# Zero-padded per-head key tiles, filled by DMA, for full-height self-attention score matmuls, with the attention output kept in the normalised-activation buffer

A Trainium2 kernel in raw Bass, reviewed for correctness before it was run.

## The reference

~~~python
import numpy as np
import jax
import jax.numpy as jnp
def _softmax(x, axis=-1):
    return jax.nn.softmax(x, axis=axis)
def _gelu(x):
    return jax.nn.gelu(x, approximate=True)
def _silu(x):
    return jax.nn.silu(x)
def _sigmoid(x):
    return jax.nn.sigmoid(x)
def _layernorm(x, axis=-1, eps=1e-05):
    m = jnp.mean(x, axis=axis, keepdims=True)
    v = jnp.var(x, axis=axis, keepdims=True)
    return (x - m) / jnp.sqrt(v + eps)
def _scatter_add(tgt, idx, src, axis=0):
    return tgt.at[idx].add(src)
def _segment_sum(src, seg, n):
    return jax.ops.segment_sum(src, seg, n)
kernel_name = 'mk_decoder_preln_d1_seqx_r8_ff6b5f'
def setup_inputs(seed: int=0):
    np.random.seed(seed)
    _w = jnp.asarray
    def _rec_inputs():
        import jax
        import jax.numpy as jnp
        _rk = jax.random.key(seed)
        x = -0.0003929 + 0.9999 * jax.random.normal(jax.random.fold_in(_rk, 1), (2, 512, 128), jnp.float32)
        _lenS = 512 - jax.random.randint(jax.random.fold_in(_rk, 7), (2,), 0, max(1, 512 // 4) + 1, jnp.int32)
        _lenS2 = 154 - jax.random.randint(jax.random.fold_in(_rk, 8), (2,), 0, max(1, 154 // 4) + 1, jnp.int32)
        _ctx_768P = jax.random.normal(jax.random.fold_in(_rk, 11), (2, 16, 96), jnp.float32)
        _ctx_768c = jax.random.dirichlet(jax.random.fold_in(_rk, 511), 0.3 * jnp.ones((16,), jnp.float32), (2, 154))
        _ctx_768t = jnp.einsum('bsk,bkd->bsd', _ctx_768c, _ctx_768P)
        _ctx_768t = _ctx_768t * jax.lax.rsqrt(jnp.mean(jnp.square(_ctx_768t)) + 1e-12) * 0.953939
        ctx_768 = -0.00055796 + 0.999787 * (_ctx_768t + 0.3 * jax.random.normal(jax.random.fold_in(_rk, 611), (2, 154, 96), jnp.float32))
        return (x, ctx_768)
    x, ctx_768 = _rec_inputs()
    def _L0_attn_setup():
        import jax, jax.numpy as jnp
        import numpy as np
        HEADS = 16
        PHI = (1.0 + np.sqrt(5.0)) / 2.0
        def phi_bias(L):
            pos = jnp.arange(L, dtype=jnp.float32) * PHI % 1.0
            dist = jnp.abs(pos[:, None] - pos[None, :])
            return jnp.log(jnp.exp(-dist) + 1e-08)
        key = jax.random.key(seed)
        k1, k2, k3, k4 = jax.random.split(key, 4)
        B, L, D = (2, 256, 128)
        x = jax.random.normal(k1, (B, L, D), dtype=jnp.float32)
        w_qkv = jax.random.normal(k2, (D, 3 * D), dtype=jnp.float32) * D ** (-0.5)
        w_proj = jax.random.normal(k3, (D, D), dtype=jnp.float32) * D ** (-0.5)
        b_proj = jax.random.normal(k4, (D,), dtype=jnp.float32) * 0.01
        return {'x': x, 'w_qkv': w_qkv, 'w_proj': w_proj, 'b_proj': b_proj}
    _L0_attn_all = _L0_attn_setup()
    _L0_attn_in = {k: v for k, v in _L0_attn_all.items() if k in ('w_qkv', 'w_proj', 'b_proj')}
    del _L0_attn_all
    def _L0_xattn_setup():
        import jax, jax.numpy as jnp
        import numpy as np
        D = 128
        L = 96
        H = 16
        EPS = 1e-05
        def layer_norm(x, g, b):
            mu = jnp.mean(x, axis=-1, keepdims=True)
            var = jnp.var(x, axis=-1, keepdims=True)
            return (x - mu) * jax.lax.rsqrt(var + EPS) * g + b
        key = jax.random.key(seed)
        ks = jax.random.split(key, 8)
        B, T, N = (4, 512, 64)
        sq = lambda d: 1.0 / np.sqrt(d)
        return {'x': jax.random.normal(ks[0], (B, T, D), jnp.float32), 'xf': jax.random.normal(ks[1], (B, N, L), jnp.float32), 'norm_g': jnp.ones((D,), jnp.float32), 'norm_b': jnp.zeros((D,), jnp.float32), 'tnorm_g': jnp.ones((L,), jnp.float32), 'tnorm_b': jnp.zeros((L,), jnp.float32), 'Wq': jax.random.normal(ks[2], (D, D), jnp.float32) * sq(D), 'bq': jnp.zeros((D,), jnp.float32), 'Wk': jax.random.normal(ks[3], (L, D), jnp.float32) * sq(L), 'bk': jnp.zeros((D,), jnp.float32), 'Wv': jax.random.normal(ks[4], (L, D), jnp.float32) * sq(L), 'bv': jnp.zeros((D,), jnp.float32)}
    _L0_xattn_all = _L0_xattn_setup()
    _L0_xattn_in = {k: v for k, v in _L0_xattn_all.items() if k in ('norm_g', 'norm_b', 'tnorm_g', 'tnorm_b', 'Wq', 'bq', 'Wk', 'bk', 'Wv', 'bv')}
    del _L0_xattn_all
    def _L0_ffn_setup():
        import jax, jax.numpy as jnp
        import numpy as np
        B, T, C, E, K, CAP, H = (8, 256, 128, 8, 2, 512, 512)
        key = jax.random.key(seed)
        ks = jax.random.split(key, 6)
        s = 0.02
        return {'x': jax.random.normal(ks[0], (B, T, C), jnp.float32), 'rw1': s * jax.random.normal(ks[1], (C, H), jnp.float32), 'rb1': jnp.zeros((H,), jnp.float32), 'rw2': s * jax.random.normal(ks[2], (H, E), jnp.float32), 'rb2': jnp.zeros((E,), jnp.float32), 'ew1': s * jax.random.normal(ks[3], (E, C, H), jnp.float32), 'eb1': jnp.zeros((E, H), jnp.float32), 'ew2': s * jax.random.normal(ks[4], (E, H, C), jnp.float32), 'eb2': jnp.zeros((E, C), jnp.float32)}
    _L0_ffn_all = _L0_ffn_setup()
    _L0_ffn_in = {k: v for k, v in _L0_ffn_all.items() if k in ('rw1', 'rb1', 'rw2', 'rb2', 'ew1', 'eb1', 'ew2', 'eb2')}
    del _L0_ffn_all
    return {'x': x, 'ctx_768': ctx_768, 'L0_attn_w_qkv': _L0_attn_in['w_qkv'], 'L0_attn_w_proj': _L0_attn_in['w_proj'], 'L0_attn_b_proj': _L0_attn_in['b_proj'], 'L0_xattn_norm_g': _L0_xattn_in['norm_g'], 'L0_xattn_norm_b': _L0_xattn_in['norm_b'], 'L0_xattn_tnorm_g': _L0_xattn_in['tnorm_g'], 'L0_xattn_tnorm_b': _L0_xattn_in['tnorm_b'], 'L0_xattn_Wq': _L0_xattn_in['Wq'], 'L0_xattn_bq': _L0_xattn_in['bq'], 'L0_xattn_Wk': _L0_xattn_in['Wk'], 'L0_xattn_bk': _L0_xattn_in['bk'], 'L0_xattn_Wv': _L0_xattn_in['Wv'], 'L0_xattn_bv': _L0_xattn_in['bv'], 'L0_ffn_rw1': _L0_ffn_in['rw1'], 'L0_ffn_rb1': _L0_ffn_in['rb1'], 'L0_ffn_rw2': _L0_ffn_in['rw2'], 'L0_ffn_rb2': _L0_ffn_in['rb2'], 'L0_ffn_ew1': _L0_ffn_in['ew1'], 'L0_ffn_eb1': _L0_ffn_in['eb1'], 'L0_ffn_ew2': _L0_ffn_in['ew2'], 'L0_ffn_eb2': _L0_ffn_in['eb2']}
def reference(x, ctx_768, L0_attn_w_qkv, L0_attn_w_proj, L0_attn_b_proj, L0_xattn_norm_g, L0_xattn_norm_b, L0_xattn_tnorm_g, L0_xattn_tnorm_b, L0_xattn_Wq, L0_xattn_bq, L0_xattn_Wk, L0_xattn_bk, L0_xattn_Wv, L0_xattn_bv, L0_ffn_rw1, L0_ffn_rb1, L0_ffn_rw2, L0_ffn_rb2, L0_ffn_ew1, L0_ffn_eb1, L0_ffn_ew2, L0_ffn_eb2):
    import jax
    import jax.numpy as jnp
    def _L0_attn_ref(x, w_qkv, w_proj, b_proj):
        import jax, jax.numpy as jnp
        import numpy as np
        HEADS = 16
        PHI = (1.0 + np.sqrt(5.0)) / 2.0
        def phi_bias(L):
            pos = jnp.arange(L, dtype=jnp.float32) * PHI % 1.0
            dist = jnp.abs(pos[:, None] - pos[None, :])
            return jnp.log(jnp.exp(-dist) + 1e-08)
        B, L, D = x.shape
        H = HEADS
        Dh = D // H
        scale = Dh ** (-0.5)
        qkv = (x @ w_qkv).reshape(B, L, 3, H, Dh)
        q = jnp.transpose(qkv[:, :, 0], (0, 2, 1, 3))
        k = jnp.transpose(qkv[:, :, 1], (0, 2, 1, 3))
        v = jnp.transpose(qkv[:, :, 2], (0, 2, 1, 3))
        attn = jnp.einsum('bhid,bhjd->bhij', q, k) * scale
        attn = attn + phi_bias(L)[None, None]
        attn = jax.nn.softmax(attn, axis=-1)
        out = jnp.einsum('bhij,bhjd->bhid', attn, v)
        out = jnp.transpose(out, (0, 2, 1, 3)).reshape(B, L, D)
        return out @ w_proj + b_proj
    def _L0_xattn_ref(x, xf, norm_g, norm_b, tnorm_g, tnorm_b, Wq, bq, Wk, bk, Wv, bv):
        import jax, jax.numpy as jnp
        import numpy as np
        D = 128
        L = 96
        H = 16
        EPS = 1e-05
        def layer_norm(x, g, b):
            mu = jnp.mean(x, axis=-1, keepdims=True)
            var = jnp.var(x, axis=-1, keepdims=True)
            return (x - mu) * jax.lax.rsqrt(var + EPS) * g + b
        B, T, _ = x.shape
        N = xf.shape[1]
        hd = D // H
        xn = layer_norm(x, norm_g, norm_b)
        xfn = layer_norm(xf, tnorm_g, tnorm_b)
        q = (xn @ Wq + bq).reshape(B, T, H, hd)
        k = (xfn @ Wk + bk).reshape(B, N, H, hd)
        v = (xfn @ Wv + bv).reshape(B, N, H, hd)
        scores = jnp.einsum('bthd,bnhd->bhtn', q, k) / jnp.sqrt(jnp.float32(hd))
        w = jax.nn.softmax(scores, axis=-1)
        y = jnp.einsum('bhtn,bnhd->bthd', w, v).reshape(B, T, D)
        return y
    def _L0_ffn_ref(x, rw1, rb1, rw2, rb2, ew1, eb1, ew2, eb2):
        import jax, jax.numpy as jnp
        import numpy as np
        B, T, C, E, K, CAP, H = (8, 256, 128, 8, 2, 512, 512)
        Bx, Tx, Cx = x.shape
        N = Bx * Tx
        logits = jax.nn.relu(x @ rw1 + rb1) @ rw2 + rb2
        vals, ids = jax.lax.top_k(logits, K)
        probs = jax.nn.softmax(vals, axis=-1)
        ids_f = ids.reshape(N * K)
        probs_f = probs.reshape(N * K)
        xr = jnp.repeat(x.reshape(N, Cx), K, axis=0)
        m = jax.nn.one_hot(ids_f, E, dtype=jnp.int32)
        pos = jnp.cumsum(m, axis=0) - 1
        pos_tok = jnp.take_along_axis(pos, ids_f[:, None], axis=1)[:, 0]
        keep = (pos_tok < CAP).astype(x.dtype)
        pos_c = jnp.clip(pos_tok, 0, CAP - 1)
        disp = jnp.zeros((E, CAP, Cx), x.dtype).at[ids_f, pos_c].add(xr * keep[:, None])
        h = jax.nn.relu(jnp.einsum('enc,ech->enh', disp, ew1) + eb1[:, None, :])
        eo = jnp.einsum('enh,ehc->enc', h, ew2) + eb2[:, None, :]
        y = eo[ids_f, pos_c] * (probs_f * keep)[:, None]
        return y.reshape(Bx, Tx, K, Cx).sum(axis=2)
    x = x + _L0_attn_ref(_layernorm(x, axis=-1), L0_attn_w_qkv, L0_attn_w_proj, L0_attn_b_proj)
    x = x + _L0_xattn_ref(_layernorm(x, axis=-1), ctx_768, L0_xattn_norm_g, L0_xattn_norm_b, L0_xattn_tnorm_g, L0_xattn_tnorm_b, L0_xattn_Wq, L0_xattn_bq, L0_xattn_Wk, L0_xattn_bk, L0_xattn_Wv, L0_xattn_bv)
    x = x + _L0_ffn_ref(_layernorm(x, axis=-1), L0_ffn_rw1, L0_ffn_rb1, L0_ffn_rw2, L0_ffn_rb2, L0_ffn_ew1, L0_ffn_eb1, L0_ffn_ew2, L0_ffn_eb2)
    return x
_drawn_inputs = setup_inputs
def setup_inputs(seed=0):
    import zlib
    import numpy as np
    out = dict(_drawn_inputs(seed))
    spreads = {'L0_xattn_norm_g': (1.0, 0.2),
     'L0_xattn_norm_b': (0.0, 0.522),
     'L0_xattn_tnorm_g': (1.0, 0.2),
     'L0_xattn_tnorm_b': (0.0, 0.1),
     'L0_xattn_bq': (0.0, 0.453),
     'L0_xattn_bk': (0.0, 0.8),
     'L0_xattn_bv': (0.0, 0.1),
     'L0_ffn_rb1': (0.0, 0.1),
     'L0_ffn_rb2': (0.0, 0.1),
     'L0_ffn_eb1': (0.0, 0.523),
     'L0_ffn_eb2': (0.0, 0.1)}
    factors = {'L0_attn_b_proj': 5.573}
    for name, (base, spread) in spreads.items():
        noise = np.random.default_rng([zlib.crc32(name.encode()), seed]).standard_normal(out[name].shape)
        drawn = base * np.exp(spread * noise) if base else spread * noise
        out[name] = jnp.asarray(drawn.astype(out[name].dtype))
    for name, factor in factors.items():
        out[name] = (out[name] * factor).astype(out[name].dtype)
    return out
~~~

## The kernel before

This version passed the check below.

Parts that the change does not touch are left out, as marked.

~~~python
from contextlib import ExitStack
import concourse.bass as bass
import numpy as np
from concourse import mybir
F32 = mybir.dt.float32
F16 = mybir.dt.float16
BF16 = mybir.dt.bfloat16
I32 = mybir.dt.int32
U32 = mybir.dt.uint32
ALU = mybir.AluOpType
ACT = mybir.ActivationFunctionType
AX = mybir.AxisListType
P = 128
B = 2
L = 512
D = 128
H = 16
DH = D // H
TT = L // P
NT = B * TT
HG = 4
G = H // HG
KC = L // P
NC = 154
CD = 96
NCB = NC - P
CW = P + 32
E = 8
F = 512
M = F // P
CAP = 512
EPS = 1e-5
SCALE = float(DH) ** -0.5
NB = 3
NS = 3
NP = 2
LIMIT = 60.0
SHIFT = 64.0
VROWS = 42
# ... lines 40 to 47 left out
def schedule():
    def attention(b):
        units = [(g, c) for g in range(G) for c in range(KC)]
        out = []
        for i, (g, c) in enumerate(units):
            out.append([("scores1", b, g, c)])
            if i > 0:
                out[-1].append(("values1", b, *units[i - 1]))
            if c == 0 and g > 0:
                out[-1].append(("out1", b, g - 1))
            if c == 1 and g > 0:
                out[-1].append(("heads1", b, g - 1))
        return out + [[("values1", b, *units[-1]), ("out1", b, G - 1)], [("heads1", b, G - 1)]]
# ... lines 61 to 83 left out
    def flat(groups):
        return [s for g in groups for s in g]
    plan = [("norm1", 0), ("turn1", 0), ("qkv", 0), ("sizes", 0)] + [("spread1", 0, g) for g in range(G)] + \
           [("flag", 0), ("guard", 0)]
    early = [[("norm1", 1)], [("vectors",)], [("turn1", 1)], [("qkv", 1)], [("context",)], [("sizes", 1)]] + \
            [[("spread1", 1, g)] for g in range(G)] + [[("flag", 1)]]
    plan += flat(weave(attention(0), early, 1))
    second = attention(1)
# ... lines 92 to 101 left out
BANKS = {
    "vectors": ["vecT"], "turn1": ["xT"], "qkv": ["q", "k", "v"], "spread1": ["sq", "sk"], "sizes": ["size"],
    "flag": ["flag"], "context": ["cT", "k2", "sk2_0", "sk2_1", "sk2_2", "sk2_3", "v2a", "v2b"],
    "heads1": ["oT"], "joined": ["aT"], "project": ["proj"], "turn2": ["x2T"], "query2": ["q2"], "spread2": ["sq2"],
# ... lines 106 to 108 left out
def build(nc, x, ctx_in, w_qkv, w_proj, wq, rw1, rw2, ew1, ew2, eb2, wkv, vectors, rows, c_bias, c_full, c_half,
# ... lines 110 to 112 left out
    for step in plan:
        for name in BANKS.get(step[0], []):
            use[(name, *step[1:])] = len(use)
    score_no = {}
    slot_no = {}
    group_no = {}
# ... lines 119 to 126 left out
    for step in plan:
# ... lines 128 to 137 left out
        if step[0] == "guard":
            scores_before[step[1]] = len(score_no)
        if step[0] == "scores1":
            slot_no[step[1:]] = len(slot_no)
            for j in range(HG):
                score_no[(*step[1:], j)] = len(score_no)
        if step[0] == "scores2":
            slot2_no[step[1:]] = len(slot2_no)
            for j in range(HG + 1):
                score_no[(*step[1:], "x", j)] = len(score_no)
        if step[0] == "out1":
            group_no[step[1:]] = len(group_no)
        if step[0] == "out2":
            group2_no[step[1:]] = len(group2_no)
    with ExitStack() as stack:
        def sb(name, shape, dt=F32):
            return stack.enter_context(nc.sbuf_tensor(name, shape, dt))
        def sem(name):
            return stack.enter_context(nc.semaphore(name))
# ... lines 157 to 164 left out
        ew2_s = sb("ew2_s", [P, E, M, D])
        eb2_s = sb("eb2_s", [E, D])
        rows_s = sb("rows_s", [P, 2 * D + E])
        bproj_s, bv_s, rb2_s = rows_s[:, 0:D], rows_s[:, D:2 * D], rows_s[:, 2 * D:2 * D + E]
        vec_s = sb("vec_s", [VROWS, P])
        col_s = sb("col_s", [P, VROWS])
        bias_s = sb("bias_s", [P, KC, L])
        full_s = sb("full_s", [P, P + E + 1])
        ident_s, iota_s, shift_s = full_s[:, 0:P], full_s[:, P:P + E], full_s[:, P + E:P + E + 1]
        half_s = sb("half_s", [P, 6 * P + 32], F16)
        spread_s = half_s[:, 0:4 * P].rearrange("p (k c) -> p k c", k=4)
        count_s = half_s[:, 4 * P:6 * P].rearrange("p (k c) -> p k c", k=2)
        size_s = half_s[:, 6 * P:6 * P + 32]
        ones_s = sb("ones_s", [64, 1])
        x_s = sb("x_s", [P, NT, D])
        xn_s = sb("xn_s", [P, NT, D])
        xT_s = sb("xT_s", [P, B * L])
        stats_s = sb("stats_s", [P, NT + 4, 6])
        mv_s = sb("mv_s", [P, NT + 4, 2])
        rstd_s = sb("rstd_s", [P, NT + 4, 4])
        qhi_s = sb("qhi_s", [P, B, L], F16)
        qlo_s = sb("qlo_s", [P, B, L], F16)
        khi_s = sb("khi_s", [P, B, L], F16)
        klo_s = sb("klo_s", [P, B, L], F16)
        sq_s = sb("sq_s", [P, B, 2, L], BF16)
        size_max_s = sb("size_max_s", [64, 2 * B])
        large_s = sb("large_s", [64, 2 * B])
        flag_s = sb("flag_s", [1, 2 * B], I32)
        max_s = sb("max_s", [P, TT, H])
        maxhi_s = sb("maxhi_s", [H, L], F16)
        maxlo_s = sb("maxlo_s", [H, L], F16)
        q16_s = sb("q16_s", [P, B, G, L], F16)
        k16_s = sb("k16_s", [P, B, G, L], F16)
        v_s = sb("v_s", [P, B, KC, H, 32])
        prob_s = sb("prob_s", [P, NP, HG, L])
        prob2_s = sb("prob2_s", [P, NP, HG, L])
        probb_s = sb("probb_s", [P, 2, L])
        o_s = sb("o_s", [P, 2, L])
        o2_s = sb("o2_s", [P, 2, L])
        rden_s = sb("rden_s", [P, 2, B * G, TT, HG])
        att_s = sb("att_s", [P, B, TT, D])
        x1_s = sb("x1_s", [P, NT, D])
        ctx_s = sb("ctx_s", [P, B, 2, CD])
        ctxT_s = sb("ctxT_s", [CD, B, CW])
        ctxT4_s = sb("ctxT4_s", [CD, B, HG, 32])
        k2hi_s = sb("k2hi_s", [P, B, CW], F16)
        k2lo_s = sb("k2lo_s", [P, B, CW], F16)
        k2_s = sb("k2_s", [P, G, B, CW], F16)
        v2a_s = sb("v2a_s", [P, B, H, 32])
        v2b_s = sb("v2b_s", [P, B, H, 32])
        top_s = sb("top_s", [P, NT, 8])
        topi_s = sb("topi_s", [P, NT, 8], U32)
        topf_s = sb("topf_s", [P, NT, 2])
        lg_s = sb("lg_s", [P, NT, E])
        pick_s = sb("pick_s", [P, NT, 2, E])
        picks_s = sb("picks_s", [P, NT, E], F16)
        pr_s = sb("pr_s", [P, NT, 4])
        gate_s = sb("gate_s", [P, NT, E])
        gate2_s = sb("gate2_s", [P, NT, 2, E])
        keep_s = sb("keep_s", [P, NT, E])
        gateT_s = sb("gateT_s", [E, B, L])
        rT_s = prob2_s[:, 0, :, :]
        hT_s = sb("hT_s", [P, 2, M, L])
        bank = [stack.enter_context(nc.psum_tensor(f"bank{i}", [P, 512], F32)) for i in range(NB)]
        sbank = [stack.enter_context(nc.psum_tensor(f"sbank{i}", [P, 512], F32)) for i in range(NS)]
        obank = stack.enter_context(nc.psum_tensor("obank", [P, 512], F32))
        obank2 = stack.enter_context(nc.psum_tensor("obank2", [P, 512], F32))
        in_x = sem("in_x")
        in_first = sem("in_first")
        in_attn = sem("in_attn")
        in_ctx = sem("in_ctx")
        in_cross = sem("in_cross")
        in_router = sem("in_router")
        in_e1 = [sem(f"in_e1_{e}") for e in range(E)]
        in_e2 = [sem(f"in_e2_{e}") for e in range(E)]
        full = [sem(f"bank_full{i}") for i in range(NB)]
        moved = [sem(f"bank_moved{i}") for i in range(NB)]
        s_full = [sem(f"scores_full{i}") for i in range(NS)]
        s_moved = [sem(f"scores_moved{i}") for i in range(NS)]
        hi_done = sem("hi_done")
        biased = sem("biased")
        slot_used = sem("slot_used")
        slot2_used = sem("slot2_used")
        squared = sem("squared")
        size_done = sem("size_done")
        row_full = [sem(f"row_scores_full{i}") for i in range(2 * B)]
        row_max = [sem(f"row_max_done{i}") for i in range(2 * B)]
        turned = [sem(f"row_max_turned{i}") for i in range(2 * B)]
        halves = [sem(f"row_max_halves{i}") for i in range(2 * B)]
        shifted = [sem(f"row_max_in_place{i}") for i in range(2 * B)]
        o_moved = sem("o_moved")
        o2_moved = sem("o2_moved")
        zeroed = sem("zeroed")
        ones_done = sem("ones_done")
        pads = sem("pads")
        xb_done = sem("xb_done")
        stats_done = sem("stats_done")
        aggr_done = sem("aggr_done")
        rstd_done = sem("rstd_done")
        var_done = sem("var_done")
        root_done = sem("root_done")
        xn_done = sem("xn_done")
        den_done = sem("den_done")
        den2_done = sem("den2_done")
        x2_done = sem("x2_done")
        route_done = sem("route_done")
        exp_done = sem("exp_done")
        pick_done = sem("pick_done")
        gate_done = sem("gate_done")
        stored = sem("stored")
        def bank_of(key):
            return bank[use[key] % NB]
        def take(pe, key):
            n = use[key]
            if n >= NB:
                pe.wait_ge(moved[n % NB], n // NB)
            return bank[n % NB]
        def filled(key):
# ... lines 283 to 290 left out
            n = use[key]
            eng.wait_ge(moved[n % NB], n // NB + 1)
        def tiles(b):
            return slice(b * TT, (b + 1) * TT)
        def too_large(eng, call):
            wait_moved(eng, ("flag", call))
            return eng.value_load(flag_s[0:1, call:call + 1], min_val=0, max_val=64)
        def operands(call):
            b = call % B
            if call < B:
                return lambda r, g: q16_s[r, b, g, :], lambda r, g: k16_s[r, b, g, :], L
            return lambda r, g: q16_s[r, b, g, :], lambda r, g: k2_s[r, g, b, 0:NC], NC
        block = stack.enter_context(nc.Block())
        @block.sync
        def _(sp):
            sp.dma_start(x_s[:, 0:TT, :], x[0].rearrange("(t p) d -> p t d", p=P)).then_inc(in_x, 16)
            sp.dma_start(wqkv_s[:, :], w_qkv).then_inc(in_first, 16)
            sp.dma_start(half_s[:, :], c_half).then_inc(in_first, 16)
            sp.dma_start(x_s[:, TT:NT, :], x[1].rearrange("(t p) d -> p t d", p=P)).then_inc(in_x, 16)
            sp.dma_start(bias_s[:, :, :], c_bias).then_inc(in_attn, 16)
            sp.dma_start(vec_s[:, :], vectors).then_inc(in_ctx, 16)
            sp.dma_start(ctx_s[:, :, 0, :], ctx_in[:, 0:P, :].rearrange("b k c -> k b c")).then_inc(in_ctx, 16)
            sp.dma_start(ctx_s[0:NCB, :, 1, :], ctx_in[:, P:NC, :].rearrange("b k c -> k b c")).then_inc(in_ctx, 16)
            sp.dma_start(rows_s[:, :], rows.partition_broadcast(P)).then_inc(in_cross, 16)
            sp.dma_start(wkv_s[:, :], wkv).then_inc(in_cross, 16)
            sp.dma_start(wproj_s[:, :], w_proj).then_inc(in_cross, 16)
            sp.dma_start(wq_s[:, :], wq).then_inc(in_cross, 16)
            sp.dma_start(rw1_s[:, :], rw1).then_inc(in_router, 16)
            sp.dma_start(rw2_s[:, :, :], rw2.rearrange("(m p) e -> p m e", p=P)).then_inc(in_router, 16)
            sp.dma_start(eb2_s[:, :], eb2).then_inc(in_router, 16)
            for e in range(E):
                sp.dma_start(ew1_s[:, e, :], ew1[e]).then_inc(in_e1[e], 16)
                sp.dma_start(ew2_s[:, e, :, :], ew2[e].rearrange("(m p) c -> p m c", p=P)).then_inc(in_e2[e], 16)
            for step in plan:
                if step[0] == "guard":
                    call = step[1]
                    with sp.If(too_large(sp, call) > 0):
                        sp.wait_ge(halves[call], 2)
                        for part, half in enumerate((maxhi_s, maxlo_s)):
                            for g in range(G):
                                for j in range(HG):
                                    p = 32 * j + 3 * DH + part
                                    sp.dma_start(q16_s[p:p + 1, call % B, g, :],
                                                 half[HG * g + j:HG * g + j + 1, :]).then_inc(shifted[call], 16)
                if step[0] != "expert_out" or step[2] != E - 1:
                    continue
                b = step[1]
                wait_moved(sp, ("y", b, E - 1))
                sp.dma_start(out[b].rearrange("(t p) d -> p t d", p=P), x1_s[:, tiles(b), :]).then_inc(stored, 16)
            sp.wait_ge(stored, 16 * B)
        @block.gpsimd
        def _(pool):
            pool.memset(ones_s[:, :], 1.0).then_inc(ones_done, 1)
            pool.memset(v_s[:, :, :, :, DH:32], 0.0).then_inc(zeroed, 1)
            pool.memset(v2a_s[:, :, :, DH:32], 0.0).then_inc(zeroed, 1)
            pool.memset(v2b_s[:, :, :, DH:32], 0.0).then_inc(zeroed, 1)
            pool.memset(mv_s[:, NT:NT + 4, :], 1.0).then_inc(pads, 1)
            pool.memset(ctxT4_s[:, :, :, :], 0.0).then_inc(pads, 1)
            pool.memset(ctxT_s[:, :, :], 0.0).then_inc(pads, 1)
            pool.memset(k2hi_s[:, :, :], 0.0).then_inc(pads, 1)
            pool.memset(k2lo_s[:, :, :], 0.0).then_inc(pads, 1)
            pool.wait_ge(zeroed, 3)
            pool.memset(v_s[:, :, :, :, DH:DH + 1], 1.0).then_inc(zeroed, 1)
            pool.memset(v2a_s[:, :, :, DH:DH + 1], 1.0).then_inc(zeroed, 1)
            pool.memset(v2b_s[:, :, :, DH:DH + 1], 1.0).then_inc(zeroed, 1)
            def squares(call):
                b = call % B
                pool.wait_ge(hi_done, hi_after[call])
                pool.tensor_tensor(sq_s[:, call % B, 0, :], qhi_s[:, b, :], qhi_s[:, b, :], ALU.mult).then_inc(squared, 1)
                k, n = (khi_s[:, b, :], L) if call < B else (k2hi_s[:, b, 0:NC], NC)
                pool.tensor_tensor(sq_s[:, call % B, 1, 0:n], k, k, ALU.mult).then_inc(squared, 1)
            squares(0)
            pool.wait_ge(in_x, 32)
            pool.wait_ge(in_cross, 16 * 4)
            def add_bias(b):
                pool.wait_ge(xn_done, normed_after[("xT", b)])
                for t in range(b * TT, (b + 1) * TT):
                    pool.tensor_tensor(x_s[:, t, :], x_s[:, t, :], bproj_s, ALU.add).then_inc(xb_done, 1)
            add_bias(0)
            for step in plan:
                if step == ("turn1", 1):
                    add_bias(1)
                if step[0] == "sizes" and step[1] > 0:
                    squares(step[1])
        @block.scalar
        def _(act):
            act.dma_start(full_s[:, :], c_full).then_inc(in_first, 16)
            act.preload_act_table_set("natural_log_exp_and_others")
            COL = {"eb1": 0, "rb1": E * M, "norm_g": E * M + M, "norm_b": E * M + M + 1,
# ... lines 380 to 392 left out
            for step in plan:
# ... lines 394 to 396 left out
                elif stage == "context":
                    roots = root(slice(NT, NT + 4))
                if stage == "vectors":
                    move(("vecT",), col_s[:, 0:VROWS], bank_of(("vecT",))[:, 0:VROWS])
# ... lines 401 to 403 left out
                elif stage == "qkv":
# ... lines 405 to 409 left out
                    act.wait_ge(zeroed, 4)
                    move(("v", b), v_s[:, b, :, :, 0:DH], ps[:, :].rearrange("p (c h d) -> p c h d", c=KC, h=H))
                elif stage == "spread1":
                    b, g = arg
                    move(("sq", b, g), q16_s[:, b, g, :], bank_of(("sq", b, g))[:, :])
                elif stage == "context":
                    ps = wait_full(act, ("k2",))
# ... lines 417 to 421 left out
                    for g in range(G):
                        move((f"sk2_{g}",), k2_s[:, g, :, :],
                             bank_of((f"sk2_{g}",))[:, 0:B * CW].rearrange("p (b k) -> p b k", b=B),
                             ACT.Identity, bias=shift_s[:, 0:1])
                elif stage == "scores1":
                    b, g, c = arg
                    slot = slot_no[arg]
                    if slot >= NP:
                        act.wait_ge(slot_used, slot - NP + 1)
                    for j in range(HG):
                        n = score_no[(*arg, j)]
                        act.wait_ge(s_full[n % NS], n // NS + 1)
                        act.activation(prob_s[:, slot % NP, j, :], sbank[n % NS][:, :], ACT.Exp,
                                       scale=SCALE).then_inc(s_moved[n % NS], 1)
                elif stage == "scores2":
                    slot = slot2_no[arg]
                    if arg[0] > 0 and arg[1] == 0:
                        wait_full(act, ("lg", arg[0] - 1))
                    if slot >= NP:
                        act.wait_ge(slot2_used, slot - NP + 1)
                    for j in range(HG + 1):
                        n = score_no[(*arg, "x", j)]
                        act.wait_ge(s_full[n % NS], n // NS + 1)
                        dst = prob2_s[:, slot % NP, j, :] if j < HG else probb_s[:, slot % 2, :]
                        act.activation(dst, sbank[n % NS][:, :], ACT.Exp,
                                       scale=SCALE).then_inc(s_moved[n % NS], 1)
                elif stage == "out1":
                    b, g = arg
                    n = group_no[arg]
                    act.wait_ge(slot_used, slot_no[(b, g, KC - 1)] + 1)
                    if n >= 2:
                        wait_full(act, ("oT", *divmod(n - 2, G)))
                    act.activation(o_s[:, n % 2, :], obank[:, :], ACT.Copy).then_inc(o_moved, 1)
                elif stage == "out2":
                    n = group2_no[arg]
                    act.wait_ge(slot2_used, slot2_no[arg] + 1)
                    if n >= 2:
                        wait_full(act, ("oT2", *divmod(n - 2, G)))
                    act.activation(o2_s[:, n % 2, :], obank2[:, :], ACT.Copy).then_inc(o2_moved, 1)
                elif stage == "joined":
# ... lines 462 to 467 left out
                elif stage == "spread2":
                    b, g = arg
                    move(("sq2", b, g), q16_s[:, b, g, :], bank_of(("sq2", b, g))[:, :])
                elif stage == "turn3":
                    b, = arg
# ... lines 473 to 483 left out
                elif stage == "hidden":
                    b, e, m = arg
                    i = b * E + e
                    if i >= 2 and m == 0:
                        wait_full(act, ("y", (i - 2) // E, (i - 2) % E))
                    move(("h", b, e, m), hT_s[:, i % 2, m, :], bank_of(("h", b, e, m))[:, :], ACT.Relu,
                         bias=column("eb1", e * M + m))
        @block.vector
        def _(dve):
# ... lines 493 to 517 left out
            def layernorm(b, src, mul=1.0, add=EPS):
# ... lines 519 to 521 left out
                for t in range(ts.start, ts.stop):
                    dve.tensor_scalar(xn_s[:, t, :], src[:, t, :], mv_s[:, t, 0:1], rstd_s[:, t, 2:3],
                                      ALU.subtract, ALU.mult).then_inc(xn_done, 1)
            def heads(key, kind, den, n, b, g):
                ps = wait_full(dve, (key, b, g))[:, :].rearrange("p (t j r) -> p t j r", t=TT, j=HG)
                dve.reciprocal(rden_s[:, kind, n, :, :], ps[:, :, :, DH]).then_inc(den, 1)
                dve.wait_ge(den, n + 1)
                dst = att_s[:, b, :, g * 32:(g + 1) * 32].rearrange("p t (j d) -> p t j d", j=HG)
                dve.tensor_tensor(dst, ps[:, :, :, 0:DH], rden_s[:, kind, n, :, :].unsqueeze(3).to_broadcast([P, TT, HG, DH]),
                                  ALU.mult).then_inc(emptied((key, b, g)), 1)
# ... lines 532 to 539 left out
            for step in plan:
# ... lines 541 to 554 left out
                elif stage == "spread1":
                    b, g = arg
                    ps = wait_full(dve, ("sk", b, g))
                    dve.tensor_scalar(k16_s[:, b, g, :], ps[:, :], shift_s[:, 0:1], None,
                                      ALU.add).then_inc(emptied(("sk", b, g)), 1)
                elif stage == "sizes":
                    call, = arg
# ... lines 562 to 630 left out
                elif stage == "scores1":
# ... lines 632 to 635 left out
                    for pair in range(2):
                        n = score_no[(*arg, 2 * pair + 1)]
                        dve.wait_ge(s_moved[(n - 1) % NS], (n - 1) // NS + 1)
                        dve.wait_ge(s_moved[n % NS], n // NS + 1)
                        pr = prob_s[:, slot % NP, 2 * pair:2 * pair + 2, :]
                        dve.tensor_tensor(pr, pr, bias_s[:, c:c + 1, :].to_broadcast([P, 2, L]),
# ... lines 642 to 733 left out
        def _(pe):
# ... lines 735 to 740 left out
            def normed(key, b):
                pe.wait_ge(xn_done, normed_after[key])
                transposes(key, lambda t: xn_s[:, b * TT + t, :])
            def spread(key, hi, lo, side, g):
                ps = take(pe, key)
                r = slice(32 * g, 32 * g + 32)
                n = hi.free_size()
                pe.matmul(ps[:, 0:n], spread_s[r, 2 * side, :], hi, start=True, stop=False)
                pe.matmul(ps[:, 0:n], spread_s[r, 2 * side + 1, :], lo, start=False, stop=True).then_inc(filled(key), 1)
            def next_scores(n):
                if n >= NS:
                    pe.wait_ge(s_moved[n % NS], n // NS)
                return sbank[n % NS]
            for step in plan:
                stage, arg = step[0], step[1:]
# ... lines 756 to 764 left out
                elif stage == "qkv":
                    b, = arg
                    wait_moved(pe, ("xT", b))
                    for i, key in enumerate(("q", "k")):
                        ps = take(pe, (key, b))
                        pe.matmul(ps[:, :], wqkv_s[:, i * D:(i + 1) * D], xT_s[:, b * L:(b + 1) * L],
                                  start=True, stop=True).then_inc(filled((key, b)), 1)
                    ps = take(pe, ("v", b))
                    for t in range(TT):
                        ins = pe.matmul(ps[:, t * D:(t + 1) * D], xT_s[:, b * L + t * P:b * L + (t + 1) * P],
                                        wqkv_s[:, 2 * D:3 * D], start=True, stop=True)
                    ins.then_inc(filled(("v", b)), 1)
                elif stage == "spread1":
                    b, g = arg
                    r = slice(32 * g, 32 * g + 32)
                    wait_moved(pe, ("q", b))
                    spread(("sq", b, g), qhi_s[r, b, :], qlo_s[r, b, :], 0, g)
                    wait_moved(pe, ("k", b))
                    spread(("sk", b, g), khi_s[r, b, :], klo_s[r, b, :], 1, g)
                elif stage == "sizes":
                    call, = arg
                    n = L if call < B else NC
                    pe.wait_ge(squared, 2 * squares_no[call] + 2)
                    ps = take(pe, ("size", call))
                    pe.matmul(ps[0:32, :], size_s, sq_s[:, call % B, 0, :], start=True, stop=True)
                    pe.matmul(ps[32:64, 0:n], size_s, sq_s[:, call % B, 1, 0:n], start=True,
                              stop=True).then_inc(filled(("size", call)), 1)
                elif stage == "flag":
                    call, = arg
                    wait_moved(pe, ("size", call))
                    pe.wait_ge(ones_done, 1)
                    ps = take(pe, ("flag", call))
                    pe.matmul(ps[0:1, 0:1], large_s[:, call:call + 1], ones_s[:, :], start=True,
                              stop=True).then_inc(filled(("flag", call)), 1)
                elif stage == "guard":
                    call, = arg
                    queries, keys, n = operands(call)
                    with pe.If(too_large(pe, call) > 0):
                        for s in range(NS):
                            used = (scores_before[call] - s + NS - 1) // NS
                            if used > 0:
                                pe.wait_ge(s_moved[s], used)
                        for g in range(G):
                            wait_moved(pe, (("sq" if call < B else "sq2"), call % B, g))
                            wait_moved(pe, ("sk", call % B, g) if call < B else (f"sk2_{g}",))
                        for i in range(H * TT):
                            h, t = divmod(i, TT)
                            r = slice(32 * (h % HG), 32 * (h % HG) + 32)
                            if i >= 2:
                                pe.wait_ge(row_max[call], i - 1)
                            pe.matmul(sbank[i % 2][:, 0:n], queries(r, h // HG)[:, t * P:(t + 1) * P],
                                      keys(r, h // HG), start=True, stop=True).then_inc(row_full[call], 1)
                        pe.wait_ge(row_max[call], H * TT)
                        for t in range(TT):
                            ins = pe.transpose(sbank[2][0:H, t * P:(t + 1) * P], max_s[:, t, :], ident_s)
                        ins.then_inc(turned[call], 1)
                        pe.wait_ge(shifted[call], 16 * 2 * H)
                elif stage == "context":
                    pe.wait_ge(xn_done, normed_after["context"])
                    ps = take(pe, ("cT",))
                    for b in range(B):
                        pe.transpose(ps[0:CD, b * CW:b * CW + P], ctx_s[:, b, 0, :], ident_s)
                        ins = pe.transpose(ps[0:CD, b * CW + P:b * CW + NC], ctx_s[0:NCB, b, 1, :],
                                           ident_s[0:NCB, 0:NCB])
                    ins.then_inc(filled(("cT",)), 1)
                    wait_moved(pe, ("cT",))
                    pe.wait_ge(in_cross, 16 * 4)
                    ps = take(pe, ("k2",))
                    pe.matmul(ps[:, 0:B * CW], wk_s, ctxT_s[:, :, :], start=True, stop=True).then_inc(filled(("k2",)), 1)
                    wait_moved(pe, ("k2",))
                    for g in range(G):
                        r = slice(32 * g, 32 * g + 32)
                        spread((f"sk2_{g}",), k2hi_s[r, :, :], k2lo_s[r, :, :], 1, g)
                    for key, src in (("v2a", lambda b: ctxT_s[:, b, 0:P]), ("v2b", lambda b: ctxT4_s[:, b, :, :])):
                        ps = take(pe, (key,))
                        for b in range(B):
                            ins = pe.matmul(ps[:, b * D:(b + 1) * D], src(b), wv_s, start=True, stop=True)
                        ins.then_inc(filled((key,)), 1)
                elif stage == "scores1":
                    b, g, c = arg
                    wait_moved(pe, ("sq", b, g))
                    wait_moved(pe, ("sk", b, g))
                    for j in range(HG):
                        n = score_no[(*arg, j)]
                        r = slice(32 * j, 32 * j + 32)
                        ps = next_scores(n)
                        pe.matmul(ps[:, :], k16_s[r, b, g, c * P:(c + 1) * P], q16_s[r, b, g, :], start=True,
                                  stop=True).then_inc(s_full[n % NS], 1)
                elif stage == "values1":
                    b, g, c = arg
                    if c == 0:
                        wait_moved(pe, ("v", b))
                        n = group_no[(b, g)]
                        if n > 0:
                            pe.wait_ge(o_moved, n)
                    slot = slot_no[arg]
                    for j in range(HG):
                        if j % 2 == 0:
                            pe.wait_ge(biased, 2 * slot + j // 2 + 1)
                        ins = pe.matmul(obank[32 * j:32 * j + 32, :], v_s[:, b, c, HG * g + j, :],
                                        prob_s[:, slot % NP, j, :], start=(c == 0), stop=(c == KC - 1))
                    ins.then_inc(slot_used, 1)
                elif stage == "scores2":
                    b, g = arg
                    wait_moved(pe, ("sq2", b, g))
                    for j in range(HG):
                        n = score_no[(*arg, "x", j)]
                        r = slice(32 * j, 32 * j + 32)
                        ps = next_scores(n)
                        pe.matmul(ps[:, :], k2_s[r, g, b, 0:P], q16_s[r, b, g, :], start=True,
                                  stop=True).then_inc(s_full[n % NS], 1)
                    n = score_no[(*arg, "x", HG)]
                    ps = next_scores(n)
                    for j in range(HG):
                        r = slice(32 * j, 32 * j + 32)
                        ins = pe.matmul(ps[r, :], k2_s[r, g, b, P:CW], q16_s[r, b, g, :], start=True, stop=True)
                    ins.then_inc(s_full[n % NS], 1)
                elif stage == "values2":
                    b, g = arg
                    if group2_no[arg] > 0:
                        pe.wait_ge(o2_moved, group2_no[arg])
# ... lines 886 to 889 left out
                    for j in range(HG):
                        n = score_no[(*arg, "x", j)]
                        pe.wait_ge(s_moved[n % NS], n // NS + 1)
                        pe.matmul(obank2[32 * j:32 * j + 32, :], v2a_s[:, b, HG * g + j, :],
                                  prob2_s[:, slot % NP, j, :], start=True, stop=False)
                    n = score_no[(*arg, "x", HG)]
                    pe.wait_ge(s_moved[n % NS], n // NS + 1)
                    for j in range(HG):
                        r = slice(32 * j, 32 * j + NCB)
                        ins = pe.matmul(obank2[32 * j:32 * j + 32, :], v2b_s[r, b, HG * g + j, :],
                                        probb_s[r, slot % 2, :], start=False, stop=True)
                    ins.then_inc(slot2_used, 1)
                elif stage == "joined":
                    b, = arg
                    wait_moved(pe, ("oT", b, G - 1))
                    transposes(("aT", b), lambda t: att_s[:, b, t, :])
                elif stage == "project":
                    b, = arg
                    wait_moved(pe, ("aT", b))
                    ps = take(pe, ("proj", b))
                    for t in range(TT):
                        ins = pe.matmul(ps[:, t * D:(t + 1) * D], xT_s[:, b * L + t * P:b * L + (t + 1) * P], wproj_s[:, :],
                                        start=True, stop=True)
                    ins.then_inc(filled(("proj", b)), 1)
                elif stage == "turn2":
                    b, = arg
                    normed(("x2T", b), b)
                elif stage == "query2":
                    b, = arg
                    wait_moved(pe, ("x2T", b))
                    ps = take(pe, ("q2", b))
                    pe.matmul(ps[:, :], wq_s[:, :], xT_s[:, b * L:(b + 1) * L], start=True,
                              stop=True).then_inc(filled(("q2", b)), 1)
                elif stage == "spread2":
                    b, g = arg
                    r = slice(32 * g, 32 * g + 32)
                    wait_moved(pe, ("q2", b))
                    spread(("sq2", b, g), qhi_s[r, b, :], qlo_s[r, b, :], 0, g)
                elif stage == "turn3":
                    normed(("x3T", arg[0]), arg[0])
                elif stage == "router_hidden":
# ... lines 931 to 933 left out
                    ps = take(pe, ("r", b, m))
                    pe.matmul(ps[:, :], rw1_s[:, m * P:(m + 1) * P], xT_s[:, b * L:(b + 1) * L], start=True,
                              stop=True).then_inc(filled(("r", b, m)), 1)
                elif stage == "logits":
                    b, = arg
# ... lines 939 to 962 left out
                elif stage == "bias_out":
# ... lines 964 to 966 left out
                    for t in range(TT):
                        ins = pe.matmul(ps[:, t * D:(t + 1) * D], gateT_s[:, b, t * P:(t + 1) * P], eb2_s[:, :],
                                        start=True, stop=True)
                    ins.then_inc(filled(("b2", b)), 1)
                elif stage == "hidden":
# ... lines 972 to 974 left out
                    ps = take(pe, ("h", b, e, m))
                    pe.matmul(ps[:, :], ew1_s[:, e, m * P:(m + 1) * P], xT_s[:, b * L:(b + 1) * L], start=True,
                              stop=True).then_inc(filled(("h", b, e, m)), 1)
                elif stage == "expert_out":
                    b, e = arg
# ... lines 980 to 996 left out
def constants():
# ... lines 998 to 1012 left out
    iota = np.tile(np.arange(E, dtype=np.float32), (P, 1))
    return {
        "bias": np.ascontiguousarray(bias.astype(np.float32).reshape(KC, P, L).transpose(1, 0, 2)),
        "full": np.concatenate([np.eye(P, dtype=np.float32), iota, shift], 1),
        "half": np.concatenate([spread.reshape(P, -1), count.reshape(P, -1), size], 1),
    }
def kernel(x, ctx_768, L0_attn_w_qkv, L0_attn_w_proj, L0_attn_b_proj, L0_xattn_norm_g, L0_xattn_norm_b,
# ... lines 1020 to 1036 left out
    for name, a in given.items():
        a = np.ascontiguousarray(a)
        arrays[name] = a
        args[name] = nc.dram_tensor(name, a.shape, mybir.dt.from_np(a.dtype), kind="ExternalInput").ap()
    out = nc.dram_tensor("out", (B, L, D), F32, kind="ExternalOutput").ap()
# ... lines 1042 to 1045 left out
~~~

## The change

The self-attention scores used 32-row matmuls, one 32-row slice per head. The change builds, for each group of four heads, a double-buffered tile `kz_s` in which each head's 32 key rows sit in an otherwise zero 128-row operand, so that every `scores1` matmul contracts over all 128 partitions. The Pool engine zeroes the tile once, and the sync queue copies the next group's key rows in while the current group runs. To make room in SBUF, `att_s` becomes a view of `xn_s`.

~~~diff
--- before.py
+++ after.py
@@ -194,16 +194,17 @@
         maxhi_s = sb("maxhi_s", [H, L], F16)
         maxlo_s = sb("maxlo_s", [H, L], F16)
         q16_s = sb("q16_s", [P, B, G, L], F16)
         k16_s = sb("k16_s", [P, B, G, L], F16)
+        kz_s = sb("kz_s", [P, 2, HG, L], F16)
         v_s = sb("v_s", [P, B, KC, H, 32])
         prob_s = sb("prob_s", [P, NP, HG, L])
         prob2_s = sb("prob2_s", [P, NP, HG, L])
         probb_s = sb("probb_s", [P, 2, L])
         o_s = sb("o_s", [P, 2, L])
         o2_s = sb("o2_s", [P, 2, L])
         rden_s = sb("rden_s", [P, 2, B * G, TT, HG])
-        att_s = sb("att_s", [P, B, TT, D])
+        att_s = xn_s[:, :, :].rearrange("p (b t) d -> p b t d", b=B)
         x1_s = sb("x1_s", [P, NT, D])
         ctx_s = sb("ctx_s", [P, B, 2, CD])
         ctxT_s = sb("ctxT_s", [CD, B, CW])
         ctxT4_s = sb("ctxT4_s", [CD, B, HG, 32])
@@ -245,8 +246,10 @@
         biased = sem("biased")
         slot_used = sem("slot_used")
         slot2_used = sem("slot2_used")
         squared = sem("squared")
+        kz_zero = sem("kz_zero")
+        kz_ready = sem("kz_ready")
         size_done = sem("size_done")
         row_full = [sem(f"row_scores_full{i}") for i in range(2 * B)]
         row_max = [sem(f"row_max_done{i}") for i in range(2 * B)]
         turned = [sem(f"row_max_turned{i}") for i in range(2 * B)]
@@ -320,9 +323,23 @@
             sp.dma_start(eb2_s[:, :], eb2).then_inc(in_router, 16)
             for e in range(E):
                 sp.dma_start(ew1_s[:, e, :], ew1[e]).then_inc(in_e1[e], 16)
                 sp.dma_start(ew2_s[:, e, :, :], ew2[e].rearrange("(m p) c -> p m c", p=P)).then_inc(in_e2[e], 16)
+            def place_keys(n):
+                b, g = divmod(n, G)
+                wait_moved(sp, ("sk", b, g))
+                if n >= 2:
+                    last = score_no[(*divmod(n - 2, G), KC - 1, HG - 1)]
+                    sp.wait_ge(s_full[last % NS], last // NS + 1)
+                for j in range(HG):
+                    r = slice(32 * j, 32 * j + 32)
+                    sp.dma_start(kz_s[r, n % 2, j, :], k16_s[r, b, g, :]).then_inc(kz_ready, 16)
+            sp.wait_ge(kz_zero, 1)
             for step in plan:
+                if step[0] == "spread1" and step[1:] == (0, 0):
+                    place_keys(0)
+                if step[0] == "scores1" and step[3] == 0 and step[1:3] != (B - 1, G - 1):
+                    place_keys(step[1] * G + step[2] + 1)
                 if step[0] == "guard":
                     call = step[1]
                     with sp.If(too_large(sp, call) > 0):
                         sp.wait_ge(halves[call], 2)
@@ -339,8 +356,9 @@
                 sp.dma_start(out[b].rearrange("(t p) d -> p t d", p=P), x1_s[:, tiles(b), :]).then_inc(stored, 16)
             sp.wait_ge(stored, 16 * B)
         @block.gpsimd
         def _(pool):
+            pool.memset(kz_s[:, :, :, :], 0.0).then_inc(kz_zero, 1)
             pool.memset(ones_s[:, :], 1.0).then_inc(ones_done, 1)
             pool.memset(v_s[:, :, :, :, DH:32], 0.0).then_inc(zeroed, 1)
             pool.memset(v2a_s[:, :, :, DH:32], 0.0).then_inc(zeroed, 1)
             pool.memset(v2b_s[:, :, :, DH:32], 0.0).then_inc(zeroed, 1)
@@ -842,15 +860,14 @@
                         ins.then_inc(filled((key,)), 1)
                 elif stage == "scores1":
                     b, g, c = arg
                     wait_moved(pe, ("sq", b, g))
-                    wait_moved(pe, ("sk", b, g))
+                    pe.wait_ge(kz_ready, 16 * HG * (b * G + g + 1))
                     for j in range(HG):
                         n = score_no[(*arg, j)]
-                        r = slice(32 * j, 32 * j + 32)
                         ps = next_scores(n)
-                        pe.matmul(ps[:, :], k16_s[r, b, g, c * P:(c + 1) * P], q16_s[r, b, g, :], start=True,
-                                  stop=True).then_inc(s_full[n % NS], 1)
+                        pe.matmul(ps[:, :], kz_s[:, (b * G + g) % 2, j, c * P:(c + 1) * P], q16_s[:, b, g, :],
+                                  start=True, stop=True).then_inc(s_full[n % NS], 1)
                 elif stage == "values1":
                     b, g, c = arg
                     if c == 0:
                         wait_moved(pe, ("v", b))
~~~

## The check

The check is the build for the chip, then a run in the instruction-level simulator with its race detector on. The run must end, and the outputs must be finite and agree with the reference within bounds. The ways it can end:

A. it passes
B. a data race: two accesses to the same memory (SBUF, PSUM or DRAM) that nothing orders, a PSUM bank conflict among them
C. a semaphore race: a wait that different increments can meet, or an increment or clear that is not ordered with a wait and can change what the wait sees
D. deadlock or hang: instructions wait on each other for ever, whether the build finds the cycle, the simulator stops, or the run times out
E. NaN or inf turns up in an output or on the way
F. wrong values: finite, but they differ from the reference by more than the check allows
G. a read of memory that was never written or still holds another tile's data, or an access out of bounds
H. the build refuses the kernel: no space, an operand or instruction that the hardware rules do not allow, or a check of the builder such as low-precision accumulation
I. the chip stops the program with an error

## The review, before the run

**SBUF space.** `kz_s` adds 2·4·512·2 = 8192 bytes per partition and the alias of `att_s` returns 4096. Adding up the listed tensors and the likely sizes of the hidden weights gives about 208,700 bytes. The Trainium skill's SBUF page puts the usable space near 208 KiB, or 212,992. It fits, with about 4 KB left.

**`att_s` over `xn_s`.** The slices agree: tile `b*TT+t` is `[b, t]`.
- `heads1` writes after `wait_full` on `oT`, and PE fills `oT` only after `turn1` has read `xn_s`.
- `norm2` writes again only after the projection, which follows the `joined` transposes.
- `heads2` follows `turn2` in the same way.
- `norm3` follows the residual add on DVE. That code is hidden, but `x2_done` suggests it is ordered.
- Pool never touches `xn_s`.

**Zero fill.** The memset increments `kz_zero`, SP waits for it, the copies follow, and PE waits on `kz_ready`. The zero rows therefore reach PE through a chain. Every row of `q16_s` is written by the `sq` move, so the zero products stay finite.

**Reuse of a `kz_s` slot.** `place_keys(n)` waits on `s_full` for score `(n-2, KC-1, HG-1)`. PE completes in order, so all sixteen matmuls of group n-2 are finished. The `score_no` key has the right form.

**Source rows.** `wait_moved(sp, ("sk", b, g))` covers the DVE write of `k16_s`, and nothing writes it later. The guard still waits on `sk` itself.

**Deadlock.** Keys for group n+1 are issued at `scores1` c = 0 of group n. They wait only for `sk` of n+1 and for the scores of n-1. PE already holds the keys for group n, so no cycle appears, the guards included.

**Counts.** Each group adds 4·16 = 64 and PE waits for `16 * HG * (b * G + g + 1)`. The totals agree, up to 512.

**Which increments make up a total.** This is the weak place. All eight groups share `kz_ready`, and nothing makes SP wait for group n's copies before it issues those of group n+1.

- Group 0: SP issues four copies after `sk(0,0)`. It passes the flag load of guard 0, and at `scores1(0,0,0)` it issues group 1's four after `sk(0,1)`, which has long been moved.
- PE waits for 64. Up to eight copies, worth 128, may be outstanding, and none of group 1's is ordered after that wait.
- The threshold of 64 can be reached with part of group 0's increments and part of group 1's, while a head's rows in slot 0 are still zero.
- Group 2's copies wait for group 0's scores, which proves 64 was reached. It does not prove that group 1 has landed. The wait for 128 has the same ambiguity against group 2, and so on to group 6. Only the last wait, for 512, needs every increment.

One SP queue does not repair this. The Trainium skill's DMA page says that completion is not FIFO per issuing engine, and that two DMAs in flight on one semaphore can satisfy a wait meant for the first. The existing code keeps `in_e1[e]` and `in_e2[e]` apart for successive loads on this queue, and its visible waits on `in_cross` and `shifted[call]` ask for the full total. One semaphore per `kz_s` slot would close it: the copies for n+2 are issued only after PE has consumed n.

In simulated time group 0's copies may well land first, so the numbers could come out right. A detector that works from ordering should still refuse the wait. The main doubt is whether it treats one queue's DMAs as completing in order. The hidden DVE wait on `in_x`, which two SP loads share, could settle that.

**Numerics.** The added products are exact zeros, so the scores are unchanged.

The least trusted place is `.then_inc(kz_ready, 16)` against `pe.wait_ge(kz_ready, ...)`.

A 0.24, B 0.08, C 0.61, D 0.02, E 0.01, F 0.01, G 0.01, H 0.02, I 0.00

Forecast: C

## The result

The version failed with a semaphore race.

~~~text
SemaphoreRace: PE (I-2534) waits for semaphore $140 kz_ready >= 64, which can be met by SP (I-85) (incremented it to 16), SP (I-86) (incremented it to 32), SP (I-87) (incremented it to 48), SP (I-88) (incremented it to 64) and also by SP (I-86) (incremented it to 32), SP (I-87) (incremented it to 48), SP (I-88) (incremented it to 64), SP (I-137) (incremented it to 80): on hardware the wait may pass after either.
~~~

## The repair

A later version passed the same check. Against the failing version:

~~~diff
--- before.py
+++ after.py
@@ -242,19 +242,19 @@
         moved = [sem(f"bank_moved{i}") for i in range(NB)]
         s_full = [sem(f"scores_full{i}") for i in range(NS)]
         s_moved = [sem(f"scores_moved{i}") for i in range(NS)]
         hi_done = sem("hi_done")
         biased = sem("biased")
         slot_used = sem("slot_used")
         slot2_used = sem("slot2_used")
         squared = sem("squared")
         kz_zero = sem("kz_zero")
-        kz_ready = sem("kz_ready")
+        kz_ready = [sem(f"kz_ready{i}") for i in range(2)]
         size_done = sem("size_done")
         row_full = [sem(f"row_scores_full{i}") for i in range(2 * B)]
         row_max = [sem(f"row_max_done{i}") for i in range(2 * B)]
         turned = [sem(f"row_max_turned{i}") for i in range(2 * B)]
         halves = [sem(f"row_max_halves{i}") for i in range(2 * B)]
         shifted = [sem(f"row_max_in_place{i}") for i in range(2 * B)]
         o_moved = sem("o_moved")
         o2_moved = sem("o2_moved")
         zeroed = sem("zeroed")
@@ -326,19 +326,19 @@
                 sp.dma_start(ew2_s[:, e, :, :], ew2[e].rearrange("(m p) c -> p m c", p=P)).then_inc(in_e2[e], 16)
             def place_keys(n):
                 b, g = divmod(n, G)
                 wait_moved(sp, ("sk", b, g))
                 if n >= 2:
                     last = score_no[(*divmod(n - 2, G), KC - 1, HG - 1)]
                     sp.wait_ge(s_full[last % NS], last // NS + 1)
                 for j in range(HG):
                     r = slice(32 * j, 32 * j + 32)
-                    sp.dma_start(kz_s[r, n % 2, j, :], k16_s[r, b, g, :]).then_inc(kz_ready, 16)
+                    sp.dma_start(kz_s[r, n % 2, j, :], k16_s[r, b, g, :]).then_inc(kz_ready[n % 2], 16)
             sp.wait_ge(kz_zero, 1)
             for step in plan:
                 if step[0] == "spread1" and step[1:] == (0, 0):
                     place_keys(0)
                 if step[0] == "scores1" and step[3] == 0 and step[1:3] != (B - 1, G - 1):
                     place_keys(step[1] * G + step[2] + 1)
                 if step[0] == "guard":
                     call = step[1]
                     with sp.If(too_large(sp, call) > 0):
@@ -855,19 +855,19 @@
                         spread((f"sk2_{g}",), k2hi_s[r, :, :], k2lo_s[r, :, :], 1, g)
                     for key, src in (("v2a", lambda b: ctxT_s[:, b, 0:P]), ("v2b", lambda b: ctxT4_s[:, b, :, :])):
                         ps = take(pe, (key,))
                         for b in range(B):
                             ins = pe.matmul(ps[:, b * D:(b + 1) * D], src(b), wv_s, start=True, stop=True)
                         ins.then_inc(filled((key,)), 1)
                 elif stage == "scores1":
                     b, g, c = arg
                     wait_moved(pe, ("sq", b, g))
-                    pe.wait_ge(kz_ready, 16 * HG * (b * G + g + 1))
+                    pe.wait_ge(kz_ready[g % 2], 16 * HG * ((b * G + g) // 2 + 1))
                     for j in range(HG):
                         n = score_no[(*arg, j)]
                         ps = next_scores(n)
                         pe.matmul(ps[:, :], kz_s[:, (b * G + g) % 2, j, c * P:(c + 1) * P], q16_s[:, b, g, :],
                                   start=True, stop=True).then_inc(s_full[n % NS], 1)
                 elif stage == "values1":
                     b, g, c = arg
                     if c == 0:
                         wait_moved(pe, ("v", b))
~~~

## Why

**The lines at fault.** Every copy made by `place_keys` increments one semaphore: `sp.dma_start(kz_s[r, n % 2, j, :], k16_s[r, b, g, :]).then_inc(kz_ready, 16)`. PE waits on it with `pe.wait_ge(kz_ready, 16 * HG * (b * G + g + 1))`. That wait treats the running total as proof that the copies of groups 0 to n have landed. The total does not say which copies supplied it.

**How the message comes about.**
- `place_keys(0)` runs at `spread1` (0, 0). Its four copies take the count, in program order, to 16, 32, 48 and 64. These are I-85 to I-88 in the tool text.
- `place_keys(1)` runs at `scores1` (0, 0, 0). Its first copy is the fifth increment, so it is the one listed as 80, I-137.
- Between the two, SP waits for the flag of guard 0 inside `too_large`, for `halves[call]` if that guard's branch is taken, and for `sk` of group 1. None of these waits depends on `kz_ready`. The `if n >= 2` branch does not run for n = 1, so the `s_full` wait is absent too.
- A threshold of 64 means `b * G + g + 1 = 1`, so the wait belongs to group 0. Each of its four `c` trips emits that wait, and the message does not say which of them I-2534 is.

Nothing orders I-137 after I-85 has completed, and nothing orders it after PE's wait. The increments of I-86, I-87, I-88 and I-137 also make 64. With part of group 0's increments and part of I-137's making the 64, PE passes while rows of a head in slot 0 may still be zero. The set of I-86, I-87, I-88 and I-137 is the second set in the tool text.

By the same reading of the printed lines, 128 can be met with increments of group 2, and so on up to 448. The tool text names one wait, for 64, so those waits are not shown failing.

**The repair.** It makes `kz_ready` a list of two semaphores. Group n increments `kz_ready[n % 2]`. PE waits on `kz_ready[g % 2]` for `16 * HG * ((b * G + g) // 2 + 1)`. G is 4, so `g % 2` equals `n % 2`. Each semaphore serves four groups, with thresholds 64, 128, 192 and 256.

The split is sufficient because of a line that was already there. `place_keys(n)` waits on `s_full` for score `(n - 2, KC - 1, HG - 1)`. PE issues that matmul only after all of group n-2's waits on the same slot semaphore. When the copies of group n are issued, every earlier increment on that semaphore has therefore arrived and has been consumed. At each wait only one set of increments can make the total.

This cures the fault and does not merely silence the check, because an early copy of group n+1 can no longer count towards group n. All the lines of the repair belong to the cure. The repair leaves the `att_s` view of `xn_s`, the `kz_zero` memset, the `s_full` guard and the full-height matmul as they were, and they had no part in the fault.

**Not settled.** No run shows whether the copies would finish in the harmful order on a chip, or what the outputs would have been.

## On a chip

It could do harm on a chip: PE could read zero rows for groups 0 and 1, or keys of group n-2 for a later group, and give finite but wrong scores with no error. This rests on the code and on the Trainium skill's DMA page, which says that completion is not in order per issuing engine and reports stale data on trn2 when two DMAs in flight shared a semaphore. How often the window would open here is not shown.

## The review in hindsight

The review was right. The deciding step was "nothing makes SP wait for group n's copies before it issues those of group n+1", followed by walking SP's program from `place_keys(0)` to `place_keys(1)` and finding only the flag and `sk` waits. It stated the consequence as the tool did: "The threshold of 64 can be reached with part of group 0's increments and part of group 1's". It also proposed one semaphore per slot, which is the repair.

It left open "whether it treats one queue's DMAs as completing in order". The tool text answers this for the checker: I-85 is left out while I-86, later on the same queue, is counted. The DMA page it had cited already said the same of the chip, so the doubt deserved less weight.

Its checks of the slot reuse, the `kz_zero` chain and the `att_s` alias are consistent with the later version passing with those lines unchanged.

## What to carry to other kernels

When a change adds a prefetch on a counting semaphore, list every DMA that can be in flight at each wait and ask whether a different subset reaches the threshold. Matching totals and a shared issuing queue do not settle it. Give each buffer slot its own semaphore, and check that a slot's next copies are issued only after the consumer has passed its wait for the previous ones and has finished reading them. A guard that protects the slot's bytes does not by itself protect the count if other slots increment the same semaphore.
